# A change to a kernel

A Trainium2 kernel in Tile for eight cores. Each change is traced through the code before it is run; then its result is given, and at the end why.

## The inputs

From the reference program:

~~~python
kernel_name = 'mk_prb_d2_jaxref_r4_730af6'
~~~

The reference program's inputs, by name, type and shape, before any split over the cores:

~~~text
L0_attn_x: bfloat16 [1, 4096, 256]
L0_attn_W_q: bfloat16 [256, 256]
L0_attn_W_k: bfloat16 [256, 256]
L0_attn_W_v: bfloat16 [256, 256]
L0_attn_W_g: bfloat16 [256, 256]
L0_attn_W_o: bfloat16 [256, 256]
L0_attn_log_decay: bfloat16 [256]
L0_ffn_expert_sel: bfloat16 [16, 256]
L0_ffn_keys: bfloat16 [16, 256, 128]
L0_ffn_values: bfloat16 [16, 128, 256]
L1_attn_Wg: bfloat16 [4, 256, 256]
L1_attn_bg: bfloat16 [4, 256]
L1_attn_Wv: bfloat16 [4, 256, 256]
L1_attn_bv: bfloat16 [4, 256]
L1_attn_Wd: bfloat16 [4, 256, 256]
L1_attn_bd: bfloat16 [4, 256]
L1_attn_gate_W: bfloat16 [256, 4]
L1_ffn_gate_w: bfloat16 [8, 256]
L1_ffn_gate_b: bfloat16 [8]
L1_ffn_expert_bias: bfloat16 [8]
L1_ffn_w1: bfloat16 [8, 256, 1024]
L1_ffn_b1: bfloat16 [8, 1024]
L1_ffn_w2: bfloat16 [8, 1024, 256]
L1_ffn_b2: bfloat16 [8, 256]
~~~

## The kernel

This version passes the check below.

~~~python
from contextlib import ExitStack
import concourse.bass as bass
import concourse.tile as tile
from concourse import mybir
from concourse.libnrt import PhysicalAddress
from concourse.replica_groups import get_dma_mask_from_physical, logical_to_physical_core_id
BF = mybir.dt.bfloat16
F32 = mybir.dt.float32
F16 = mybir.dt.float16
I32 = mybir.dt.int32
A = mybir.AluOpType
ACT = mybir.ActivationFunctionType
AX = mybir.AxisListType
NT = 4
NB = 15
NS = NB * 64
PAIRS = [range(b, min(b + 2, NB)) for b in range(0, NB, 2)]
class Pinned:
    on = False
    def __init__(self, tc, engine):
        self.tc, self.engine = tc, engine
    def __getattr__(self, name):
        call = getattr(self.engine, name)
        def pinned(*args, **kw):
            ins = call(*args, **kw)
            return self.tc.keep_in_program_order(ins) if Pinned.on else ins
        return pinned
GROUPS = [list(range(8))]
def input_shard_spec():
    return {"L0_attn_x": (None, ("core_a", "core_b", "hbm"), None)}
def kernel(tc, ins, outs):
    nc = tc.nc
    ins = {k: v[:] for k, v in ins.items()}
    out = outs[0]
    Pinned.on = False
    PE, DVE, AC = (Pinned(tc, e) for e in (nc.tensor, nc.vector, nc.scalar))
    x_in = ins["L0_attn_x"]
    pid = nc.vector.partition_id()
    with ExitStack() as st:
        cp = st.enter_context(tc.sbuf_pool(name="const", bufs=1))
        wp = st.enter_context(tc.sbuf_pool(name="work", bufs=1))
        sp = st.enter_context(tc.sbuf_pool(name="stream", bufs=3))
        zp = st.enter_context(tc.sbuf_pool(name="zs", bufs=5))
        dp = st.enter_context(tc.tile_pool(name="dram", bufs=1, space=bass.MemoryType.DRAM))
        pm = st.enter_context(tc.psum_pool(name="pm", bufs=4))
        pa = st.enter_context(tc.psum_pool(name="pa", bufs=1))
        ps = st.enter_context(tc.psum_pool(name="ps", bufs=2))
        def sb(shape, dt, name, pool=wp, tag=None):
            return pool.tile(shape, dt, name=name, tag=tag or name)
        def mm(o, l, r, start, stop):
            return PE.matmul(o, l, r, start=start, stop=stop, skip_group_check=True)
        def after(later, earlier, kind=mybir.DependencyClass.NoSync):
            tc.add_manual_dep(later.ins, earlier.ins.name, mybir.DependencyInfo(kind, mybir.DependencyReason.DATA), reason="queue order")
        x = sb([128, NT, 256], BF, "x")
        xr = x_in[0].rearrange("(j p) d -> p j d", p=128)
        nc.sync.dma_start(out=x[:, 0:2], in_=xr[:, 0:2])
        nc.scalar.dma_start(out=x[:, 2:4], in_=xr[:, 2:4])
        W5 = sb([128, 5, 2, 256], BF, "W5", cp)
        w5 = {}
        for i, n in enumerate(("q", "k", "g", "v", "o")):
            src = ins["L0_attn_W_" + n]
            w5[n] = W5[:, i]
            nc.sync.dma_start(out=w5[n], in_=src.rearrange("(o p) d -> p o d", p=128) if n == "o" else src.rearrange("(p o) d -> p o d", o=2))
        sm24 = sb([24, 256], BF, "sm24", cp)
        nc.scalar.dma_start(out=sm24[0:16, :], in_=ins["L0_ffn_expert_sel"])
        nc.scalar.dma_start(out=sm24[16:24, :], in_=ins["L1_ffn_gate_w"])
        ld = sb([128, 1], BF, "ld", cp)
        nc.scalar.dma_start(out=ld[:], in_=ins["L0_attn_log_decay"][0:1].partition_broadcast(128))
        keys = sb([128, 16, 2, 128], BF, "keys", tag="T4a")
        for q in range(2):
            nc.sync.dma_start(out=keys[:, q * 8:(q + 1) * 8], in_=ins["L0_ffn_keys"][q * 8:(q + 1) * 8].rearrange("e (p k) h -> p e k h", k=2))
        vals = sb([128, 16, 256], BF, "vals", tag="T4b")
        def load_vals(q):
            return nc.sync.dma_start(out=vals[:, q * 8:(q + 1) * 8], in_=ins["L0_ffn_values"][q * 8:(q + 1) * 8].rearrange("e h v -> h e v"))
        load_vals(0)
        ones = sb([128, 128], BF, "ones", cp)
        nc.vector.memset(ones[:], 1.0)
        mhalf = sb([128, NT], F32, "mhalf", cp)
        nc.vector.memset(mhalf[:], -0.5)
        warm = sb([128, 1], F32, "warm", cp)
        nc.scalar.activation(out=warm[:], in_=mhalf[:, 0:1], func=ACT.Sigmoid)
        pw = ps.tile([128, 4, 128], F32, name="pt")
        for i in range(8):
            mm(pw[:], ones[:], ones[:].unsqueeze(1).broadcast_to([128, 4, 128]), start=True, stop=True)
        ident = sb([128, 128], BF, "ident", cp)
        nc.gpsimd.affine_select(out=ident[:], in_=ones[:], pattern=[[1, 128]], compare_op=A.is_equal, fill=0.0, base=0, channel_multiplier=-1)
        class LN:
            def __init__(self, src, name):
                self.src = src
                self.last = None
                self.xn = sb([128, NT, 256], BF, name + "xn")
                self.xT = sb([128, 2, 512], BF, name + "xT")
                self.mv = sb([128, NT, 2], F32, name + "mv")
                self.rs = sb([128, NT], F32, name + "rs")
            def stats(self, js):
                for j in js:
                    st6 = sp.tile([128, 6], F32, name="st6")
                    bn = nc.vector.bn_stats(out=st6[:], in_=self.src[:, j])
                    if j == js[0] and self.last is not None:
                        after(bn, self.last)
                    nc.vector.bn_aggr(out=self.mv[:, j], in_=st6[:])
                s = slice(js[0], js[-1] + 1)
                self.last = nc.vector.tensor_scalar(out=self.rs[:, s], in0=self.mv[:, s, 1], scalar1=1e-5, scalar2=None, op0=A.add)
                nc.gpsimd.tensor_tensor(out=self.rs[:, s], in0=self.rs[:, s], in1=mhalf[:, s], op=A.pow)
            def norm(self, js, copy):
                for j in js:
                    nc.vector.tensor_scalar(out=self.xn[:, j], in0=self.src[:, j], scalar1=self.mv[:, j, 0:1], scalar2=self.rs[:, j:j + 1], op0=A.subtract, op1=A.mult)
                n = len(js)
                ptt = ps.tile([128, 2, n, 128], BF, name="pt")
                for i, j in enumerate(js):
                    for k in range(2):
                        nc.tensor.transpose(ptt[:, k, i], self.xn[:, j, k::2], ident[:])
                return copy(out=self.xT[:, :, js[0] * 128:(js[-1] + 1) * 128], in_=ptt[:].rearrange("p k j t -> p k (j t)"))
        smT = sb([128, 2, 24], BF, "smT", cp)
        pt = ps.tile([128, 2, 24], BF, name="pt")
        for k in range(2):
            nc.tensor.transpose(pt[:, k], sm24[:, k::2], ident[0:24, 0:24])
        nc.scalar.copy(out=smT[:], in_=pt[:])
        Msb = sb([128, 2, 256], BF, "Msb", cp)
        pM = pm.tile([128, 2, 256], F32, name="mm")
        for d1 in range(2):
            for o in range(2):
                mm(pM[:, d1], w5["q"][:, o, d1::2], w5["k"][:, o], start=(d1 == 0 and o == 0), stop=(d1 == 1 and o == 1))
        nc.scalar.copy(out=Msb[:], in_=pM[:])
        ln1 = LN(x, "a")
        for js in ((0, 1), (2, 3)):
            ln1.stats(js)
        ln1.norm((0, 1), nc.scalar.copy)
        last_x = ln1.norm((2, 3), nc.vector.tensor_copy)
        xT = ln1.xT
        wT = {}
        for n in ("v", "g", "o"):
            t = sb([128, 2, 256], BF, "wT_" + n, cp)
            pt = pa.tile([128, 2, 256], BF, name="pt_" + n, tag="acc1" if n == "g" else "acc0")
            for o in range(2):
                for k in range(2):
                    nc.tensor.transpose(pt[:, k, o * 128:(o + 1) * 128], w5[n][:, o, k::2], ident[:])
            (nc.scalar.copy if n == "g" else nc.vector.tensor_copy)(out=t[:], in_=pt[:])
            wT[n] = t
        m01 = sb([128, 128], BF, "m01", cp)
        nc.gpsimd.affine_select(out=m01[:], in_=ones[:], pattern=[[1, 128]], compare_op=A.is_ge, fill=0.0, base=0, channel_multiplier=-1)
        nc.gpsimd.affine_select(out=m01[:], in_=m01[:], pattern=[[-32, 4], [0, 32]], compare_op=A.is_ge, fill=0.0, base=0, channel_multiplier=1)
        dec = sb([128, 1], F32, "dec", cp)
        nc.scalar.activation(out=dec[:], in_=ld[:], func=ACT.Sigmoid)
        dmask = sb([128, 128], F32, "dmask", cp)
        dstep = sb([128, 128], F32, "dstep", cp)
        ds_ = nc.vector.tensor_scalar(out=dstep[:], in0=m01[:], scalar1=dec[:], scalar2=None, op0=A.mult)
        after(ds_, last_x)
        nc.vector.tensor_tensor_scan(out=dmask[:], data0=dstep[:], data1=ident[:], initial=0.0, op0=A.mult, op1=A.add)
        U = sb([128, 128], BF, "U", cp)
        nc.gpsimd.affine_select(out=U[:], in_=ones[:], pattern=[[1, 128]], compare_op=A.is_ge, fill=0.0, base=-1, channel_multiplier=-1)
        def iota(shape, dt, name, pattern, base, cm):
            t = sb(shape, dt, name, cp)
            nc.gpsimd.iota(t[:], pattern=pattern, base=base, channel_multiplier=cm, allow_small_or_imprecise_dtypes=True)
            return t
        iot = iota([128, NS], F16, "iot", [[1, NS]], 0, 0)
        k64 = iota([128, 7], F32, "k64", [[64, 7]], 64, 0)
        e64 = iota([128, 8], F32, "e64", [[64, 8]], 0, 0)
        eb = iota([128, 8], F32, "eb", [[-64, 8]], 448, 0)
        sidx = iota([128, 8], F32, "sidx", [[128, 8]], 0, 1)
        bidx = iota([128, 8], F32, "bidx", [[1, 8]], 0, 0)
        rsel = sb([128, 8, 9], BF, "rsel", cp)
        nc.gpsimd.affine_select(out=rsel[:], in_=ones[:, 0:72].rearrange("p (r i) -> p r i", i=9), pattern=[[1, 8], [-1, 9]], compare_op=A.is_equal, fill=0.0, base=0, channel_multiplier=0)
        rev = iota([128, 8], F32, "rev", [[-1, 8]], 8, 0)
        id16 = sb([128, 128], F16, "id16", cp)
        nc.gpsimd.tensor_copy(out=id16[:], in_=ident[:])
        f8 = sb([64, 8], F32, "f8", cp)
        f8_ = nc.vector.tensor_reduce(out=f8[:], in_=ident[0:64, 0:64].rearrange("p (e f) -> p f e", e=8), axis=AX.X, op=A.add)
        e8 = sb([64, 8], F32, "e8", cp)
        e8_ = nc.vector.tensor_reduce(out=e8[:], in_=ident[0:64, 0:64].rearrange("p (e f) -> p e f", e=8), axis=AX.X, op=A.add)
        nc.vector.tensor_tensor(out=e8[:], in0=e8[:], in1=bidx[0:64], op=A.mult)
        after(f8_, ds_)
        after(e8_, f8_)
        mysel = sb([128, 9], BF, "mysel", cp)
        my_ = nc.vector.tensor_copy(out=mysel[:], in_=rsel[:].rearrange("p r i -> p (r i)")[:, bass.ds(pid * 9, 9)])
        after(my_, e8_)
        pdv = sb([64, 1], F32, "pdv", cp)
        nc.vector.tensor_reduce(out=pdv[:], in_=e8[:], axis=AX.X, op=A.add)
        b24 = sb([24, 128], BF, "b24", cp)
        for i, n in enumerate(("bg", "bv", "bd")):
            nc.gpsimd.dma_start(out=b24[i * 8:(i + 1) * 8, :], in_=ins["L1_attn_" + n].rearrange("m (h p) -> (m h) p", p=128))
        b1n = sb([128, 128], BF, "b1n", cp)
        nc.gpsimd.memset(b1n[64:128], 0.0)
        nc.gpsimd.dma_start(out=b1n[0:64], in_=ins["L1_ffn_b1"].rearrange("e (f p) -> (e f) p", p=128))
        y = sb([128, 8, 256], BF, "y")
        nc.gpsimd.memset(y[64:128, 7], 0.0)
        nc.gpsimd.dma_start(out=y[64:72, 7], in_=ins["L1_ffn_b2"])
        gW = sb([128, 2, 4], BF, "gW", cp)
        nc.gpsimd.dma_start(out=gW[:], in_=ins["L1_attn_gate_W"].rearrange("(p k) m -> p k m", k=2))
        gb = sb([128, 2, 8], BF, "gb", cp)
        nc.gpsimd.dma_start(out=gb[:, 0], in_=ins["L1_ffn_gate_b"].partition_broadcast(128))
        nc.gpsimd.dma_start(out=gb[:, 1], in_=ins["L1_ffn_expert_bias"].partition_broadcast(128))
        gbs = sb([128, 12], F32, "gbs", cp)
        nc.gpsimd.memset(gbs[:, 8:12], 0.0)
        nc.gpsimd.tensor_tensor(out=gbs[:, 0:8], in0=gb[:, 0], in1=gb[:, 1], op=A.add)
        bT = sb([128, 88], F32, "bT", cp)
        r1 = sb([128, NT, 256], F32, "r1")
        for j in range(NT):
            nc.gpsimd.tensor_scalar(out=r1[:, j], in0=x[:, j], scalar1=ln1.mv[:, j, 0:1], scalar2=ln1.rs[:, j:j + 1], op0=A.subtract, op1=A.mult)
            nc.gpsimd.tensor_tensor(out=r1[:, j], in0=r1[:, j], in1=x[:, j], op=A.add)
        selT = sb([16, 512], BF, "selT")
        p = pm.tile([128, 512], F32, name="mm")
        for k in range(2):
            mm(p[0:16, :], smT[:, k, 0:16], xT[:, k], start=(k == 0), stop=(k == 1))
        nc.scalar.activation(out=selT[:], in_=p[0:16, :], func=ACT.Sigmoid)
        wa = {}
        for n in ("Wg", "Wv", "Wd"):
            wa[n] = sb([128, 4, 2, 256], BF, "a" + n, cp)
        def load_wa(m2, names=("Wg", "Wv", "Wd")):
            return [nc.sync.dma_start(out=wa[n][:, m2 * 2:m2 * 2 + 2], in_=ins["L1_attn_" + n][m2 * 2:m2 * 2 + 2].rearrange("m (p k) e -> p m k e", k=2)) for n in names]
        selb = [sb([128, 8, 512], BF, f"selb{i}", tag=("T10", "S0")[i]) for i in range(2)]
        sel_d = dp.tile([16, 512], BF, name="sel_d")
        to_sel = nc.sync.dma_start(out=sel_d[:], in_=selT[:])
        after(load_vals(1), to_sel)
        for q in range(4):
            last_sel = nc.sync.dma_start(out=selb[q // 2][:, q % 2 * 4:q % 2 * 4 + 4], in_=sel_d[q * 4:(q + 1) * 4, :].flatten().partition_broadcast(128))
        def after_sel(d):
            after(d, last_sel)
        for d in load_wa(0) + load_wa(1):
            after_sel(d)
        w1 = sb([128, 8, 2, 1024], BF, "w1", cp)
        w2 = sb([128, 8, 8, 256], BF, "w2", cp)
        for e in range(0, 8, 2):
            after_sel(nc.sync.dma_start(out=w1[:, e:e + 2], in_=ins["L1_ffn_w1"][e:e + 2].rearrange("e (p k) f -> p e k f", k=2)))
            after_sel(nc.sync.dma_start(out=w2[:, e:e + 2], in_=ins["L1_ffn_w2"][e:e + 2].rearrange("e (f p) d -> p e f d", p=128)))
        YT = sb([128, 2, 512], BF, "YT")
        gate = sb([128, 2, 512], BF, "gate")
        for o in range(2):
            p = pm.tile([128, 512], F32, name="mm")
            for k in range(2):
                mm(p[:], Msb[:, k, o::2], xT[:, k], start=(k == 0), stop=(k == 1))
            (nc.vector.tensor_copy if o else nc.scalar.copy)(out=YT[:, o], in_=p[:])
        V = sb([128, NT, 256], BF, "V")
        for j2 in range(2):
            p = pm.tile([128, 2, 256], F32, name="mm")
            for j in range(2):
                for k in range(2):
                    jj = j2 * 2 + j
                    mm(p[:, j], xT[:, k, jj * 128:(jj + 1) * 128], wT["v"][:, k], start=(j == 0 and k == 0), stop=(j == 1 and k == 1))
            nc.vector.tensor_copy(out=V[:, j2 * 2:j2 * 2 + 2], in_=p[:])
        for o in range(2):
            p = pm.tile([128, 512], F32, name="mm")
            for k in range(2):
                mm(p[:], wT["g"][:, k, o * 128:(o + 1) * 128], xT[:, k], start=(k == 0), stop=(k == 1))
            nc.scalar.activation(out=gate[:, o], in_=p[:], func=ACT.Sigmoid)
        ST = sb([128, NT, 128], BF, "ST")
        p = pm.tile([128, NT, 128], F32, name="mm")
        for j in range(NT):
            for k in range(2):
                mm(p[:, j], xT[:, k, j * 128:(j + 1) * 128], YT[:, k, j * 128:(j + 1) * 128], start=(j == 0 and k == 0), stop=(j == NT - 1 and k == 1))
        nc.vector.tensor_tensor(out=ST[:], in0=p[:], in1=dmask[:].unsqueeze(1).broadcast_to([128, NT, 128]), op=A.mult)
        acc = [pa.tile([128, 2, 256], F32, name=f"acc{i}") for i in range(2)]
        scT = sb([128, 16, 512], BF, "scT", tag="T2")
        x1 = sb([128, NT, 256], F32, "x1")
        ln2 = LN(x1, "b")
        xT2 = ln2.xT
        def scores(hf, groups=range(8)):
            ts = slice(hf * 256, hf * 256 + 256)
            for e2 in groups:
                p = pm.tile([128, 2, 256], F32, name="mm")
                for i in range(2):
                    for k in range(2):
                        mm(p[:, i], keys[:, e2 * 2 + i, k], xT[:, k, ts], start=(i == 0 and k == 0), stop=(i == 1 and k == 1))
                o = scT[:, e2 * 2:e2 * 2 + 2, ts]
                sl = selb[e2 // 4][:, e2 % 4 * 2:e2 % 4 * 2 + 2, ts]
                if e2 % 2 or (hf == 0 and e2 < 4):
                    nc.scalar.activation(out=o, in_=p[:], func=ACT.Relu)
                    nc.vector.tensor_tensor(out=o, in0=o, in1=sl, op=A.mult)
                else:
                    nc.vector.scalar_tensor_tensor(out=o, in0=p[:], scalar=0.0, in1=sl, op0=A.max, op1=A.mult)
        def val(j):
            for o in range(2):
                mm(acc[j // 2][:, j % 2], gO[:, o, j * 128:(j + 1) * 128], wT["o"][:, o], start=(j % 2 == 0 and o == 0), stop=False)
            for e in range(16):
                last = mm(acc[j // 2][:, j % 2], scT[:, e, j * 128:(j + 1) * 128], vals[:, e], start=False, stop=(e == 15))
            return last
        def resid(j):
            nc.vector.tensor_tensor(out=x1[:, j], in0=acc[j // 2][:, j % 2], in1=r1[:, j], op=A.add)
        def ln2_of(j):
            resid(j)
            ln2.stats((j,))
            ln2.norm((j,), nc.scalar.copy)
        scores(0, range(2))
        gO = sb([128, 2, 512], BF, "gO")
        for o in range(2):
            p = pm.tile([128, NT, 128], F32, name="mm")
            for j in range(NT):
                mm(p[:, j], V[:, j, o * 128:(o + 1) * 128], ST[:, j], start=(j == 0), stop=(j == NT - 1))
            nc.vector.tensor_tensor(out=gO[:, o], in0=p[:].rearrange("p j t -> p (j t)"), in1=gate[:, o], op=A.mult)
        scores(0, range(2, 8))
        for j in range(2):
            v_ = val(j)
            if j == 0:
                first_val = v_
            ln2_of(j)
        pt = ps.tile([128, 88], BF, name="pt")
        btr = nc.tensor.transpose(pt[:, 0:24], b24[:], ident[0:24, 0:24])
        after(btr, first_val)
        nc.tensor.transpose(pt[:, 24:88], b1n[0:64], ident[0:64, 0:64])
        nc.scalar.copy(out=bT[:], in_=pt[:])
        scores(1)
        for j in range(2, 4):
            val(j)
            ln2_of(j)
        xn2 = ln2.xn
        hA = sb([128, 2, 8, 512], BF, "hA", tag="T2")
        hs, Ac = hA[:, 0], hA[:, 1]
        snd = sb([128, 2, 8], F32, "snd")
        rcv = sb([128, 8, 16], F32, "rcv")
        SRC = (("Wg", ACT.Sigmoid), ("Wv", ACT.Tanh), ("Wd", ACT.Sigmoid))
        Z = [None] * 8
        def gate_v(c, lo, hi):
            zg, zv, _, xs = (t[:, lo:hi] for t in Z[c])
            (nc.gpsimd if 0 < c < 4 else DVE).tensor_tensor(out=xs, in0=zg, in1=zv, op=A.mult)
        def proj(c, lo, hi):
            m, h = c // 2, c % 2
            if Z[c] is None:
                Z[c] = [zp.tile([128, 512], F32 if n == "Wd" else BF, name="z" + n, bufs=5 if n == "Wd" else 4) for n, _ in SRC] + [zp.tile([128, 512], BF, name="xs")]
            n_ = hi - lo
            fit = 512 // n_
            banks = [pm.tile([128, 512], F32, name="mm") for _ in range(0, 3, fit)]
            pz = [banks[i // fit][:, i % fit * n_:(i % fit + 1) * n_] for i in range(3)]
            for i, (n, f) in enumerate(SRC):
                first, last = i % fit == 0, i % fit == fit - 1 or i == 2
                for k in range(2):
                    mm(pz[i], wa[n][:, m, k, h * 128:(h + 1) * 128], xT2[:, k, lo:hi], start=(k == 0 and first), stop=(k == 1 and last))
            for i, (n, f) in enumerate(SRC):
                AC.activation(out=Z[c][i][:, lo:hi], in_=pz[i], func=f, bias=bT[:, i * 8 + c:i * 8 + c + 1])
            if c < 4:
                gate_v(c, lo, hi)
            a = Z[c][2][:, lo:hi]
            if c < 4:
                (nc.gpsimd if c else DVE).tensor_scalar(out=a, in0=a, scalar1=0.998, scalar2=0.001, op0=A.mult, op1=A.add)
            else:
                AC.activation(out=a, in_=a, func=ACT.Copy, scale=0.998, bias=0.001)
        def scan_h(c, lo=0, hi=512):
            return DVE.tensor_tensor_scan(out=hs[:, c, lo:hi], data0=Z[c][2][:, lo:hi], data1=Z[c][3][:, lo:hi], initial=hs[:, c, lo - 1:lo] if lo else 0.0, op0=A.mult, op1=A.add)
        def scan_a(c):
            DVE.tensor_tensor_scan(out=Ac[:, c], data0=Z[c][2][:], data1=Z[c][2][:], initial=1.0, op0=A.mult, op1=A.bypass)
        def scan(c):
            scan_h(c)
            scan_a(c)
        def tails(c):
            return (nc.gpsimd if c < 6 else DVE).tensor_copy(out=snd[:, :, c], in_=hA[:, :, c, 511])
        def weigh(c):
            e = nc.gpsimd if c < 7 else DVE
            for i in range(2):
                e.tensor_tensor(out=hA[:, i, c], in0=hA[:, i, c], in1=combb[:, c // 2], op=A.mult)
        def add_up(c):
            e = nc.gpsimd if c < 6 else DVE
            e.tensor_tensor(out=hs[:, c], in0=hs[:, c], in1=hs[:, c - 2], op=A.add)
        for c in range(2):
            proj(c, 0, 384)
        scan_h(0, 0, 384)
        lg = sb([128, NT, 12], F32, "lg")
        p = pa.tile([128, NT, 12], F32, name="plg", tag="acc0")
        for j in range(NT):
            for k in range(2):
                mm(p[:, j, 0:8], xT2[:, k, j * 128:(j + 1) * 128], smT[:, k, 16:24], start=(j == 0 and k == 0), stop=False)
                mm(p[:, j, 8:12], xT2[:, k, j * 128:(j + 1) * 128], gW[:, k], start=False, stop=(j == NT - 1 and k == 1))
        nc.vector.tensor_tensor(out=lg[:], in0=p[:], in1=gbs[:].unsqueeze(1).broadcast_to([128, NT, 12]), op=A.add)
        def top1(v, n, name):
            mx = sb([128, NT], F32, name + "mx")
            c = sb([128, NT, n], F32, name + "c")
            m2 = sb([128, NT], F32, name + "m2")
            hot = sb([128, NT, n], BF if n == 8 else F32, name + "h")
            def b(t):
                return t[:].unsqueeze(2).broadcast_to([128, NT, n])
            nc.vector.tensor_reduce(out=mx[:], in_=v, axis=AX.X, op=A.max)
            nc.vector.tensor_tensor(out=c[:], in0=v, in1=b(mx), op=A.is_equal)
            nc.vector.tensor_tensor(out=c[:], in0=c[:], in1=rev[:, 8 - n:8].unsqueeze(1).broadcast_to([128, NT, n]), op=A.mult)
            nc.vector.tensor_reduce(out=m2[:], in_=c[:], axis=AX.X, op=A.max)
            nc.vector.tensor_tensor(out=hot[:], in0=c[:], in1=b(m2), op=A.is_equal)
            return mx, hot
        _, oh = top1(lg[:, :, 0:8], 8, "oh")
        pr = pa.tile([128, NT + 1, 8], F32, name="prk", tag="acc1")
        seq = []
        for j in range(NT):
            seq += [(j, ones, i) for i in range(j)] + [(j, U, j)]
        seq += [(NT, ones, i) for i in range(NT)]
        for n, (j, l, i) in enumerate(seq):
            mm(pr[:, j], l[:], oh[:, i], start=(n == 0), stop=(n == len(seq) - 1))
        rk = sb([128, NT + 1, 8], F32, "rk")
        nc.vector.tensor_copy(out=rk[:], in_=pr[:])
        ge = sb([128, 8, 7], F32, "ge")
        nc.vector.tensor_tensor(out=ge[:], in0=rk[:, NT].unsqueeze(2).broadcast_to([128, 8, 7]), in1=k64[:].unsqueeze(1).broadcast_to([128, 8, 7]), op=A.is_gt)
        ob = sb([128, 8], F32, "ob")
        nc.vector.tensor_reduce(out=ob[:], in_=ge[:], axis=AX.X, op=A.add)
        c0 = sb([128, 8], F32, "c0")
        nc.vector.scalar_tensor_tensor(out=c0[:], in0=ob[:], scalar=-64.0, in1=eb[:], op0=A.mult, op1=A.add)
        oi = sb([128, 8], F32, "oi")
        nc.vector.tensor_tensor_scan(out=oi[:], data0=ob[:], data1=ob[:], initial=0.0, op0=A.add, op1=A.bypass)
        ovr = sb([128, NT, 8], F32, "ovr")
        nc.vector.scalar_tensor_tensor(out=ovr[:], in0=rk[:, 0:NT], scalar=64.0, in1=oh[:], op0=A.is_ge, op1=A.mult)
        rke = sb([128, NT, 8], F32, "rke")
        nc.gpsimd.tensor_tensor(out=rke[:], in0=rk[:, 0:NT], in1=e64[:].unsqueeze(1).broadcast_to([128, NT, 8]), op=A.add)
        nc.gpsimd.tensor_tensor(out=rke[:], in0=rke[:], in1=oh[:], op=A.mult)
        le = sb([64, 7, 8], F32, "le")
        nc.vector.tensor_tensor(out=le[:], in0=oi[0:64].unsqueeze(1).broadcast_to([64, 7, 8]), in1=bidx[0:64, 0:7].unsqueeze(2).broadcast_to([64, 7, 8]), op=A.is_le)
        ef = sb([64, 7], F32, "ef")
        ef_ = nc.vector.tensor_reduce(out=ef[:], in_=le[:], axis=AX.X, op=A.add)
        eidx = sb([1, 7], I32, "eidx")
        nc.vector.tensor_scalar(out=eidx[:], in0=ef[0:1], scalar1=7.0, scalar2=None, op0=A.min)
        cst = sb([128, 8], F32, "cst")
        cst_ = nc.vector.scalar_tensor_tensor(out=cst[:], in0=oi[:], scalar=64.0, in1=c0[:], op0=A.mult, op1=A.add)
        def b8(t):
            return t[:].unsqueeze(1).broadcast_to([128, NT, 8])
        po = sb([128, NT, 8], F32, "po")
        po_ = nc.vector.tensor_tensor(out=po[:], in0=ovr[:], in1=b8(cst), op=A.mult)
        base = sb([128, NT], F32, "base")
        base_ = nc.vector.tensor_reduce(out=base[:], in_=rke[:], axis=AX.X, op=A.add)
        after(base_, po_)
        after(ef_, po_)
        pos = sb([128, NT], F32, "pos")
        nc.vector.tensor_reduce(out=pos[:], in_=po[:], axis=AX.X, op=A.add)
        nc.vector.tensor_tensor(out=pos[:], in0=pos[:], in1=base[:], op=A.add)
        pos16 = sb([128, NT], F16, "pos16")
        nc.gpsimd.tensor_copy(out=pos16[:], in_=pos[:])
        P = []
        for j in range(NT):
            t = sb([128, NS], BF, f"P{j}", tag=("YT", "gate", "V", "gO")[j])
            last_P = nc.vector.tensor_scalar(out=t[:], in0=iot[:], scalar1=pos[:, j:j + 1], scalar2=None, op0=A.is_equal)
            P.append(t)
        W = [None] * NB
        ovb = sb([128, 7, 8], F32, "ovb")
        for e in range(8):
            W[e] = (w1[:, e], w2[:, e], bT[:, 24 + e * 8:32 + e * 8], e * 64)
        stags = ["T4a", "T4b", "S0"]
        def load_overflow(b, hold=None):
            rv = nc.sync.value_load(eidx[0:1, b:b + 1], min_val=0, max_val=7)
            if b < 3:
                sg = sb([128, 4096], BF, f"sg{b}", tag=stags[b])
                a1 = sg[:, 0:2048].rearrange("p (k f) -> p k f", k=2)
                a2 = sg[:, 2048:4096].rearrange("p (f d) -> p f d", f=8)
            else:
                a1, a2 = w1[:, b - 3], w2[:, b - 3]
            nc.sync.dma_start(out=a1, in_=ins["L1_ffn_w1"][bass.ds(rv, 1)].rearrange("o (p k) f -> p (o k) f", k=2))
            d = nc.sync.dma_start(out=a2, in_=ins["L1_ffn_w2"][bass.ds(rv, 1)].rearrange("o (f p) d -> p (o f) d", p=128))
            if hold is not None:
                after(d, hold, mybir.DependencyClass.Sync)
            W[8 + b] = (a1, a2, ovb[:, b], 512 + b * 64)
        for b in range(3):
            load_overflow(b)
        g4 = lg[:, :, 8:12]
        t1, h1 = top1(g4, 4, "g1")
        g4b = sb([128, NT, 4], F32, "g4b")
        nc.vector.scalar_tensor_tensor(out=g4b[:], in0=h1[:], scalar=-3e38, in1=g4, op0=A.mult, op1=A.add)
        t2, h2 = top1(g4b[:], 4, "g2")
        dlt = sb([128, NT], F32, "dlt")
        wA = sb([128, NT], F32, "wA")
        wB = sb([128, NT], F32, "wB")
        nc.vector.tensor_tensor(out=dlt[:], in0=t1[:], in1=t2[:], op=A.subtract)
        nc.scalar.activation(out=wA[:], in_=dlt[:], func=ACT.Sigmoid)
        nc.scalar.activation(out=wB[:], in_=dlt[:], func=ACT.Sigmoid, scale=-1.0)
        comb = sb([128, NT, 4], BF, "comb")
        nc.vector.tensor_tensor(out=h1[:], in0=h1[:], in1=wA[:].unsqueeze(2).broadcast_to([128, NT, 4]), op=A.mult)
        nc.vector.tensor_tensor(out=h2[:], in0=h2[:], in1=wB[:].unsqueeze(2).broadcast_to([128, NT, 4]), op=A.mult)
        nc.vector.tensor_tensor(out=comb[:], in0=h1[:], in1=h2[:], op=A.add)
        for c in (2, 0, 1, 3, 4):
            proj(c, 0 if c > 1 else 384, 512)
        ev = [sb([128, 8, 256], BF, f"ev{j}", cp, tag=("aWg", "aWv", "aWd", "W5")[j]) for j in range(NT)]
        car = sb([128, 3, 8, 9], F32, "car")
        DVE.memset(car[:, 0:2], 0.0)
        cin = sb([128, 8], F32, "cin")
        dg = sb([128, 8, 128], BF, "dg", tag="axn")
        def open_exchange():
            return st.enter_context(tc.collective(replica_groups=GROUPS, shared_outs=[rcv[:]] + [t[:] for t in ev], sems=1 + NT))
        def carries():
            cc.remote_dma_broadcast_einops(rcv[:], snd[:].rearrange("p i c -> p (i c)"), remote_sem=cc.sems[0], repeat="R p f -> S p R f")
            cc.wait_inc(cc.sems[0], 16, acquire=[rcv[:]])
        def carry_in(fill):
            fill = iter(fill)
            for i in range(2):
                DVE.tensor_copy(out=car[:, 1 - i, :, 1:9], in_=rcv[:, :, i * 8:i * 8 + 8].rearrange("p r c -> p c r"))
            next(fill)()
            cf = [car[:, i].rearrange("p c r -> p (c r)") for i in range(3)]
            DVE.tensor_tensor_scan(out=cf[2], data0=cf[0], data1=cf[1], initial=0.0, op0=A.mult, op1=A.add)
            next(fill)()
            DVE.tensor_tensor(out=car[:, 2], in0=car[:, 2], in1=mysel[:].unsqueeze(1).broadcast_to([128, 8, 9]), op=A.mult)
            next(fill)()
            DVE.tensor_reduce(out=cin[:], in_=car[:, 2], axis=AX.X, op=A.add)
            next(fill)()
            for c in range(8):
                if c % 3 < 2:
                    DVE.tensor_scalar(out=dg[:, c], in0=ident[:], scalar1=cin[:, c:c + 1], scalar2=None, op0=A.mult)
                else:
                    AC.activation(out=dg[:, c], in_=ident[:], func=ACT.Copy, scale=cin[:, c:c + 1])
        xg = [sb([128, NS], BF, f"xg{k}", tag=("x", "axT")[k]) for k in range(2)]
        def gather(lo, hi):
            for k in range(2):
                p = pm.tile([128, 512], F32, name="mm")
                for j in range(NT):
                    mm(p[:, 0:hi - lo], xn2[:, j, k::2], P[j][:, lo:hi], start=(j == 0), stop=(j == NT - 1))
                AC.copy(out=xg[k][:, lo:hi], in_=p[:, 0:hi - lo])
        def up(b, bias_on_pe=False):
            a1, a2, bias, lo = W[b]
            ph = pm.tile([128, 8, 64], F32, name="mm")
            for f in range(8):
                for k in range(2):
                    mm(ph[:, f], a1[:, k, f * 128:(f + 1) * 128], xg[k][:, lo:lo + 64], start=(f == 0 and k == 0), stop=(f == 7 and k == 1 and not bias_on_pe))
            hT = sp.tile([128, 8, 64], BF, name="hT", bufs=6)
            if bias_on_pe:
                pick = ident[:, b * 8:b * 8 + 8] if b < 8 else bsel[:, b - 8]
                mm(ph[:], b1n[:], pick.unsqueeze(2).broadcast_to([128, 8, 64]), start=False, stop=True)
                AC.activation(out=hT[:], in_=ph[:], func=ACT.Relu)
            else:
                hb = sp.tile([128, 8, 64], BF, name="hb")
                DVE.tensor_tensor(out=hb[:], in0=ph[:], in1=bias.unsqueeze(2).broadcast_to([128, 8, 64]), op=A.add)
                AC.activation(out=hT[:], in_=hb[:], func=ACT.Relu)
            return hT
        def down(s_, hts):
            py = ps.tile([128, 256], F32, name="pt")
            for f in range(8):
                for i, hT in enumerate(hts):
                    mm(py[i * 64:(i + 1) * 64], hT[:, f], W[PAIRS[s_][i]][1][:, f], start=(f == 0), stop=(f == 7))
            n = 64 * len(hts)
            AC.copy(out=y[0:n, s_], in_=py[0:n])
        eh = sb([64, 7], F32, "eh")
        eh_ = DVE.tensor_scalar(out=eh[:], in0=ef[:], scalar1=pdv[:], scalar2=None, op0=A.is_equal)
        after(eh_, last_P)
        bsel = sb([128, 7, 8], BF, "bsel")
        nc.gpsimd.memset(bsel[64:128], 0.0)
        DVE.tensor_tensor(out=bsel[0:64], in0=eh[:].unsqueeze(2).broadcast_to([64, 7, 8]), in1=f8[:].unsqueeze(1).broadcast_to([64, 7, 8]), op=A.mult)
        PT = sb([128, 8, 512], BF, "PT", tag="T10")
        nc.gpsimd.memset(PT[64:128, 7], 0.0)
        pt = ps.tile([128, 512], BF, name="pt")
        for j in range(NT):
            PE.transpose(pt[64:72, j * 128:(j + 1) * 128], oh[:, j], ident[:])
        AC.copy(out=PT[64:72, 7], in_=pt[64:72])
        posb = sb([128, 512], F16, "posb", tag="ST")
        def pos_rows():
            pb = pa.tile([128, NT, 128], F32, name="ppos", tag="acc1")
            for j in range(NT):
                mm(pb[:, j], pos16[:, j:j + 1].broadcast_to([128, 128]), id16[:], start=(j == 0), stop=(j == NT - 1))
            AC.copy(out=posb[:], in_=pb[:].rearrange("p j t -> p (j t)"))
        combb = sb([128, 4, 512], BF, "combb", tag="r1")
        def comb_rows(m):
            p = pa.tile([128, NT, 128], F32, name=f"pcb{m}", tag=f"acc{m % 2}")
            for j in range(NT):
                mm(p[:, j], comb[:, j, m:m + 1].broadcast_to([128, 128]), ident[:], start=(j == 0), stop=(j == NT - 1))
            AC.copy(out=combb[:, m], in_=p[:].rearrange("p j t -> p (j t)"))
        def place(s_):
            n = 64 * len(PAIRS[s_])
            DVE.tensor_scalar(out=PT[0:n, s_], in0=posb[0:n], scalar1=sidx[0:n, s_:s_ + 1], scalar2=None, op0=A.is_equal)
        def tok(j):
            return slice(j * 128, (j + 1) * 128), acc2[j % 2][:, j // 2]
        def add_hs(j, c):
            ts, o = tok(j)
            mm(o[:, c % 2 * 128:(c % 2 + 1) * 128], hs[:, c, ts], ident[:], start=False, stop=False)
        def add_carry(j, c):
            ts, o = tok(j)
            mm(o[:, c % 2 * 128:(c % 2 + 1) * 128], Ac[:, c, ts], dg[:, c], start=False, stop=False)
        def scatter(j, s_, stop=False):
            ts, o = tok(j)
            mm(o, PT[:, s_, ts], y[:, s_], start=(j < 2 and s_ == 0), stop=stop)
        def pair(s_):
            down(s_, [H[b] for b in PAIRS[s_]])
        H = {}
        Pinned.on = True
        after(scan_h(0, 384, 512), last_P)
        scan_a(0)
        comb_rows(0)
        gather(0, 512)
        pos_rows()
        tails(0)
        weigh(0)
        gather(512, NS)
        scan(1)
        tails(1)
        weigh(1)
        scan_h(2)
        H[0] = up(0)
        H[1] = up(1)
        scan_a(2)
        scan_h(3)
        comb_rows(1)
        for s_ in range(4):
            c = 2 + s_
            if s_ < 3:
                proj(5 + s_, 0, 512)
            tails(c)
            weigh(c)
            add_up(c)
            if s_ == 3:
                H[10] = up(10, True)
            pair(s_)
            if s_ < 2:
                load_overflow(3 + 2 * s_)
                if s_ == 0:
                    load_overflow(4)
            H[2 * s_ + 2] = up(2 * s_ + 2)
            H[2 * s_ + 3] = up(2 * s_ + 3)
            if s_ == 0:
                pbs = pa.tile([128, 7, 8], F32, name="pbs", tag="acc0")
                mm(pbs[:], b1n[:], bsel[:], start=True, stop=True)
                AC.copy(out=ovb[:], in_=pbs[:])
            elif s_ < 3:
                comb_rows(s_ + 1)
            gate_v(4 + s_, 0, 512)
            scan_a(3 + s_)
            scan_h(4 + s_)
        cc = open_exchange()
        acc2 = [pa.tile([128, 2, 256], F32, name=f"acc{i}") for i in range(2)]
        tails(6)
        weigh(6)
        H[11] = up(11, True)
        pair(4)
        scan_a(7)
        snd_ = tails(7)
        carries()
        load_overflow(6, snd_)
        H[12] = up(12, True)
        H[13] = up(13, True)
        pair(5)
        for s_ in range(6):
            place(s_)
        weigh(7)
        pair(6)
        H[14] = up(14, True)
        carry_in([lambda: place(6), lambda: place(7), lambda: add_up(6), lambda: add_up(7)])
        for j in range(2):
            for s_ in range(6):
                scatter(j, s_)
        for c in (6, 7):
            for j in range(NT):
                add_hs(j, c)
        pair(7)
        for j in range(NT):
            ts, o = tok(j)
            for s_ in range(0 if j >= 2 else 6, 7):
                scatter(j, s_)
            for c in range(8):
                add_carry(j, c)
            scatter(j, 7, j >= 2)
            DVE.tensor_tensor(out=ev[j][:, 0], in0=o, in1=x1[:, j], op=A.add)
        outr = out[0].rearrange("(r j p) d -> j p r d", r=8, p=128)
        for arm in tc.SwitchCoreId([mybir.EngineType.Pool, mybir.EngineType.SP]):
            r = arm.logical % 8
            first = arm.logical - r
            phys = [logical_to_physical_core_id(first + q, arm.node_id_4) for q in range(8)]
            masks = [get_dma_mask_from_physical(ph, phys[0]) for ph in phys]
            if r:
                pa_ = PhysicalAddress.from_phys(phys[0], node_id=arm.node_id_4)
                for j in range(NT):
                    cc.remote_dma(ev[j][:, r], ev[j][:, 0], remote_sem=cc.sems[1 + j], pid=pa_.pnc, routing_id=pa_.rid, dma_engine_mask=masks[r])
            else:
                for j in range(NT):
                    cc.wait_inc(cc.sems[1 + j], sum(m.bit_count() for m in masks[1:]), acquire=[ev[j][:, 1:8]])
                def store(j, lo, hi):
                    nc.sync.dma_start(out=outr[j][:, lo:hi], in_=ev[j][:, lo:hi])
                store(0, 0, 1)
                for j in range(NT):
                    if j + 1 < NT:
                        store(j + 1, 0, 1)
                    store(j, 1, 8)
~~~

## The check

Each version is built for the chip and then run in the instruction-level simulator with its race detector on. The run must end, and the outputs must be finite and agree with the reference within bounds. A version can fail by a data race, a semaphore race, a deadlock, NaN or inf, wrong values, a read of memory that it has not written, or a refusal by the build. The simulator fills memory that was never written with NaN and refuses most reads of bytes that still belong to an earlier tile. Tile gives a tile its slot at its first write; tiles of one tag take their slots in the order in which the code first writes them, while other ready work may be reordered; a deadlock over slots is found when the kernel is built. The race detector takes semaphore waits and drains, with what follows from them, as order. Queue order serves between TensorE's matmuls and transposes, except in the row-tile case below; on another engine it does not order a compute instruction's write after an earlier compute instruction's read, whatever the distance. It also counts as data races, when nothing orders them, two engines on one PSUM bank and 32-partition quadrant, reads included; two matmuls from different row tiles of one tiling mode into one bank and quadrant; and two Pool instructions in which different Q7 cores both read or both write the same 16 partitions, the cores being counted from each operand's start partition. A wait on an engine's compute instruction covers its earlier compute instructions. Most reads of SBUF or PSUM bytes last written under another tensor's name are refused, padding included.

## Change 1, to the kernel above

~~~diff
--- before.py
+++ after.py
@@ -111,10 +111,11 @@
                     for k in range(2):
                         nc.tensor.transpose(ptt[:, k, i], self.xn[:, j, k::2], ident[:])
                 return copy(out=self.xT[:, :, js[0] * 128:(js[-1] + 1) * 128], in_=ptt[:].rearrange("p k j t -> p k (j t)"))
-        smT = sb([128, 2, 24], BF, "smT", cp)
-        pt = ps.tile([128, 2, 24], BF, name="pt")
+        smT = sb([128, 2, 136], BF, "smT", cp)
+        pt = ps.tile([128, 2, 136], F32, name="pt")
         for k in range(2):
-            nc.tensor.transpose(pt[:, k], sm24[:, k::2], ident[0:24, 0:24])
+            mm(pt[:, k, 0:128], sm24[:, k::2], ident[0:24, 0:16].unsqueeze(1).broadcast_to([24, 8, 16]), start=(k == 0), stop=False)
+            mm(pt[:, k, 128:136], sm24[:, k::2], ident[0:24, 16:24], start=False, stop=(k == 1))
         nc.scalar.copy(out=smT[:], in_=pt[:])
         Msb = sb([128, 2, 256], BF, "Msb", cp)
         pM = pm.tile([128, 2, 256], F32, name="mm")
@@ -198,22 +199,24 @@
         for j in range(NT):
             nc.gpsimd.tensor_scalar(out=r1[:, j], in0=x[:, j], scalar1=ln1.mv[:, j, 0:1], scalar2=ln1.rs[:, j:j + 1], op0=A.subtract, op1=A.mult)
             nc.gpsimd.tensor_tensor(out=r1[:, j], in0=r1[:, j], in1=x[:, j], op=A.add)
-        selT = sb([16, 512], BF, "selT")
+        selT = sb([128, 512], BF, "selT")
         p = pm.tile([128, 512], F32, name="mm")
         for k in range(2):
-            mm(p[0:16, :], smT[:, k, 0:16], xT[:, k], start=(k == 0), stop=(k == 1))
-        nc.scalar.activation(out=selT[:], in_=p[0:16, :], func=ACT.Sigmoid)
+            mm(p[:], smT[:, k, 0:128], xT[:, k], start=(k == 0), stop=(k == 1))
+        nc.scalar.activation(out=selT[:], in_=p[:], func=ACT.Sigmoid)
         wa = {}
         for n in ("Wg", "Wv", "Wd"):
             wa[n] = sb([128, 4, 2, 256], BF, "a" + n, cp)
         def load_wa(m2, names=("Wg", "Wv", "Wd")):
             return [nc.sync.dma_start(out=wa[n][:, m2 * 2:m2 * 2 + 2], in_=ins["L1_attn_" + n][m2 * 2:m2 * 2 + 2].rearrange("m (p k) e -> p m k e", k=2)) for n in names]
         selb = [sb([128, 8, 512], BF, f"selb{i}", tag=("T10", "S0")[i]) for i in range(2)]
-        sel_d = dp.tile([16, 512], BF, name="sel_d")
-        to_sel = nc.sync.dma_start(out=sel_d[:], in_=selT[:])
+        sel_d = dp.tile([8, 512], BF, name="sel_d")
+        to_sel = nc.sync.dma_start(out=sel_d[:], in_=selT[8:16, :])
         after(load_vals(1), to_sel)
-        for q in range(4):
-            last_sel = nc.sync.dma_start(out=selb[q // 2][:, q % 2 * 4:q % 2 * 4 + 4], in_=sel_d[q * 4:(q + 1) * 4, :].flatten().partition_broadcast(128))
+        for q in range(2):
+            last_sel = nc.sync.dma_start(out=selb[1][:, q * 4:q * 4 + 4], in_=sel_d[q * 4:(q + 1) * 4, :].flatten().partition_broadcast(128))
+        for e in range(8):
+            nc.vector.stream_shuffle(out=selb[0][:, e].bitcast(F32), in_=selT[:].bitcast(F32), mask=[e] * 32)
         def after_sel(d):
             after(d, last_sel)
         for d in load_wa(0) + load_wa(1):
@@ -237,7 +240,7 @@
                 for k in range(2):
                     jj = j2 * 2 + j
                     mm(p[:, j], xT[:, k, jj * 128:(jj + 1) * 128], wT["v"][:, k], start=(j == 0 and k == 0), stop=(j == 1 and k == 1))
-            nc.vector.tensor_copy(out=V[:, j2 * 2:j2 * 2 + 2], in_=p[:])
+            nc.scalar.copy(out=V[:, j2 * 2:j2 * 2 + 2], in_=p[:])
         for o in range(2):
             p = pm.tile([128, 512], F32, name="mm")
             for k in range(2):
@@ -356,7 +359,7 @@
         p = pa.tile([128, NT, 12], F32, name="plg", tag="acc0")
         for j in range(NT):
             for k in range(2):
-                mm(p[:, j, 0:8], xT2[:, k, j * 128:(j + 1) * 128], smT[:, k, 16:24], start=(j == 0 and k == 0), stop=False)
+                mm(p[:, j, 0:8], xT2[:, k, j * 128:(j + 1) * 128], smT[:, k, 128:136], start=(j == 0 and k == 0), stop=False)
                 mm(p[:, j, 8:12], xT2[:, k, j * 128:(j + 1) * 128], gW[:, k], start=False, stop=(j == NT - 1 and k == 1))
         nc.vector.tensor_tensor(out=lg[:], in0=p[:], in1=gbs[:].unsqueeze(1).broadcast_to([128, NT, 12]), op=A.add)
         def top1(v, n, name):
~~~

### Trace

**Step 1. Hunks in diff order.**
- smT/pt: `smT` grows from `[128, 2, 24]` to `[128, 2, 136]` BF; `pt` (pool `ps`, tag "pt") becomes F32. Two transposes become four matmuls against `ident`.
- selT: grows from 16 to 128 partitions; `p` (pool `pm`, tag "mm") is now written and read in full.
- sel_d: shrinks to `[8, 512]`; the broadcast loop falls from four DMAs to two, filling `selb[1]` only. `selb[0]` (tag "T10") is filled by eight `nc.vector.stream_shuffle`.
- V: the evacuation moves from VectorE to ScalarE.
- Gate logits: the `smT` slice moves from `16:24` to `128:136`.

**Step 2. What do the four matmuls put into `pt`?** `mm(pt[:, k, 0:128], sm24[:, k::2], ident[0:24, 0:16].unsqueeze(1).broadcast_to([24, 8, 16]), ...)` has K=24, M=128, N=8·16=128. Column 16r+i gets the sum over p of sm24[p, 2d+k]·ident[p, i], which is sm24[i, 2d+k]. Column 0 is expert 0, column 17 (r=1) is expert 1, column 127 (r=7) is expert 15. The second matmul, N=8, picks rows 16..23, the gate rows DMAed by `sm24[16:24, :]`. Products are bf16 by 1.0 summed with zeros, so the later rounding to BF is exact.

**Step 3. Accumulation flags.** `pt` is 2·136·4 = 1088 bytes, inside one 2 KiB bank; `pw` in the same tag already takes a full 2048. k=0 opens with start=True; per the Trainium skill's PSUM page that clears the bits of the whole bank on the quadrants written, all four for M=128. The other three matmuls have start=False and disjoint columns: 128:136, then 136:264, then 264:272. Each finds its bits clear and overwrites. All 272 columns are written before `nc.scalar.copy(out=smT[:], in_=pt[:])`. All four read partitions 0..23, so they share one row tile, and queue order suffices between them.

**Step 4. Are the operands legal?** The output view is `[128, 128]` while the moving view is `[24, 8, 16]`. Element counts agree, and each operand carries its own step pattern. Other matmuls here give both sides one shape, so no printed line shows whether the builder insists on that; the Trainium skill does not say. This remains a small open risk. `ident` is written by the earlier `affine_select`, and its zero step is a legal element step.

**Step 5. The sel logits.** `mm(p[:], smT[:, k, 0:128], xT[:, k], ...)` has M=128, N=512, one bank, with start on k=0. Row m holds expert m mod 16. Sigmoid writes all 128 rows of `selT`. `selT[8:16, :]` is experts 8..15, since rows 8..15 are the r=0 copy.

**Step 6. Does `selb[1]` still hold the right experts?** q=0 writes slots 0..3 from `sel_d` rows 0..3, experts 8..11; q=1 writes slots 4..7 from rows 4..7, experts 12..15. In `scores`, `selb[e2 // 4][:, e2 % 4 * 2: ...]` for e2=4 reads slots 0,1 of `selb[1]` for experts 8,9. For e2=7 it reads slots 6,7, experts 14,15. The indices agree.

**Step 7. The shuffles.** `nc.vector.stream_shuffle(out=selb[0][:, e].bitcast(F32), in_=selT[:].bitcast(F32), mask=[e] * 32)` moves 256 fp32 words per partition. Taken as a 32-way permutation inside each quadrant, partition 32q+i gets row 32q+e, and (32q+e) mod 16 = e for e in 0..7. At e=0 rows 0, 32, 64, 96 all hold expert 0; at e=3 rows 3, 35, 67, 99 hold expert 3; at e=7 rows 7, 39, 71, 103 hold expert 7. Thus every partition of slot e holds expert e.

Could the fp32 view produce NaN? Its exponent comes from the odd bf16 element, a sigmoid no greater than 1.0 (0x3f80), so each word is finite. A same-dtype move changes no bits of a normal number. Rows start at multiples of 1024 bytes, so 4-byte alignment holds. Input and output both start at partition 0, and there is only one input.

**Step 8. Ordering and slots.** The shuffles read `selT` after ScalarE and write `selb[0]` before the DVE multiplies; these are ordinary tile accesses that Tile tracks, provided the bitcast keeps the tensor, which is the usual meaning of such a view. T10 is first written by `selb[0]`, then by `PT`'s memset after `scores`: code order is preserved. S0 is `selb[1]`, then `sg2`, as before. `last_sel` is still assigned, by q=1, and the held loads remain edges to an earlier DMA. The shuffles wait only on `selT`, whose chain is `smT`, `xT`, one "mm" bank and ScalarE; none of these waits on the shuffles. No cycle forms.

**Step 9. V on ScalarE and the gate slice.** ScalarE can read PSUM and write bf16 to SBUF; consumers of `V` are matmuls tracked by Tile. `smT[:, k, 128:136]` is the gate block from step 2. Apart from the `selT` matmuls of step 5, no other line reads `smT`.

**Step 10. Space, in bytes per partition with 32-byte rounding.** `selT` already took 1024 on every partition; only `smT` grows, 96 to 544, which is +448.
- const: small tiles, masks and biases through `bT` (with W5 and smT at 544) 16096, wa 12288, w1 and w2 65536: 93920.
- work: big tiles (x, T4a, T4b, LN, y, r1, selT, T10, S0, YT, gate, V, ST, T2, x1, gO) 82048, small tiles 4160: 86208.
- stream: 96 + 3072 + 6144 = 9312. zs: 4096 + 4096 + 10240 + 5120 = 23552.

The sum is 212992, exactly 208 KiB. The Trainium skill's SBUF page gives 224 KiB minus 16 KiB as about 208 KiB usable. The new total sits on that line rather than over it; any further unseen reservation of more than 0 bytes would tip it. The printed lines do not show one.

**Step 11. Weighing.** Values, indices, bits, slots and order all close. Two build risks remain: the exact space fit and the unequal matmul view shapes. The riskiest new access is the shuffle into `selb[0]`; `mask=[e] * 32` with the 16-row repeat in `smT[:, k, 0:128]` closes it. The forecast is a pass, with a build refusal as the main alternative.

Verdict before the run: it passes the check (chance of passing: 71 in 100).

### Result

The version was refused by the build.

~~~text
ValueError: Not enough space for pool "zs" with 23 kb per partition, max_allocated=0 in MemoryType.SB. There was 22.84375 kb per partition left
Pool allocated at kernel.py:59
~~~

## Trying a fix

The message gives pool "zs" a need of 23 kb, 23552 bytes per partition, and 22.84375 kb left, 23392 bytes: it is 160 short. Step 10 counts the same 23552 but takes the whole sum of 212992 as fitting. The line `smT = sb([128, 2, 136], BF, "smT", cp)` set this off: it adds 448 bytes to "const", where only 288 were free. Its 128 repeated columns cost 512 bytes for the whole kernel, yet only the `selT` matmuls read them; the gate logits need eight columns. A repair has to free at least 160 bytes. Placing the repeated columns in tag "T2", whose `scT` is first written later in `scores`, frees 512 without touching the repeat, the shuffles or any buffer count.

~~~diff
--- before.py
+++ after.py
@@ -112,10 +112,12 @@
                         nc.tensor.transpose(ptt[:, k, i], self.xn[:, j, k::2], ident[:])
                 return copy(out=self.xT[:, :, js[0] * 128:(js[-1] + 1) * 128], in_=ptt[:].rearrange("p k j t -> p k (j t)"))
-        smT = sb([128, 2, 136], BF, "smT", cp)
+        smR = sb([128, 2, 128], BF, "smR", tag="T2")
+        smT = sb([128, 2, 8], BF, "smT", cp)
         pt = ps.tile([128, 2, 136], F32, name="pt")
         for k in range(2):
             mm(pt[:, k, 0:128], sm24[:, k::2], ident[0:24, 0:16].unsqueeze(1).broadcast_to([24, 8, 16]), start=(k == 0), stop=False)
             mm(pt[:, k, 128:136], sm24[:, k::2], ident[0:24, 16:24], start=False, stop=(k == 1))
-        nc.scalar.copy(out=smT[:], in_=pt[:])
+        nc.scalar.copy(out=smR[:], in_=pt[:, :, 0:128])
+        nc.scalar.copy(out=smT[:], in_=pt[:, :, 128:136])
         Msb = sb([128, 2, 256], BF, "Msb", cp)
         pM = pm.tile([128, 2, 256], F32, name="mm")
@@ -203,5 +205,5 @@
         p = pm.tile([128, 512], F32, name="mm")
         for k in range(2):
-            mm(p[:], smT[:, k, 0:128], xT[:, k], start=(k == 0), stop=(k == 1))
+            mm(p[:], smR[:, k], xT[:, k], start=(k == 0), stop=(k == 1))
         nc.scalar.activation(out=selT[:], in_=p[:], func=ACT.Sigmoid)
         wa = {}
@@ -360,5 +362,5 @@
         for j in range(NT):
             for k in range(2):
-                mm(p[:, j, 0:8], xT2[:, k, j * 128:(j + 1) * 128], smT[:, k, 128:136], start=(j == 0 and k == 0), stop=False)
+                mm(p[:, j, 0:8], xT2[:, k, j * 128:(j + 1) * 128], smT[:, k], start=(j == 0 and k == 0), stop=False)
                 mm(p[:, j, 8:12], xT2[:, k, j * 128:(j + 1) * 128], gW[:, k], start=False, stop=(j == NT - 1 and k == 1))
         nc.vector.tensor_tensor(out=lg[:], in0=p[:], in1=gbs[:].unsqueeze(1).broadcast_to([128, NT, 12]), op=A.add)
~~~

`smT` falls from 544 to 32 bytes and `smR` lives inside the larger T2 slot, so the total drops 512 and the shortfall of 160 becomes 352 spare. T2 is first written by `smR`, then `scT`, then `hA`, in code order. `scT` waits for the two `selT` matmuls, which wait on nothing of `scT`. The remaining risk is a fault hidden so far, in the unequal matmul views or in the shuffles' bitcast. Chance of passing: 80 in 100.

The patched version passed the check.

The run confirms the space fit, the T2 order `smR`, `scT`, `hA`, and that nothing hidden by the first fault fails this check; the patched version was not run on a chip. The patch cures the shortage and keeps the whole change. It adds one ScalarE copy, and makes the first write of `scT` wait for the `selT` matmuls that read `smR`. The printed code shows no other place that needs mending.

## Why change 1 failed

The rule comes from the message: the last SBUF pool must fit the bytes that the earlier pools leave. No other SBUF tile of the change grows in bytes per partition, because a tile with fewer partitions still reserves its bytes on all 128, so `selT` already cost 1024. What protected the passing kernel was slack of 288 bytes, with an `smT` of 96.

On a chip. The build refuses this version, so no program exists and nothing reaches a chip.

The trace in hindsight. Step 10 went wrong, in its conclusion and not its sum. Recounted, const 93920, work 86208, stream 9312 and zs 23552 do give 212992. It then set that against "exactly 208 KiB" and decided the total "sits on that line rather than over it", although the SBUF page gives only "≈208 KiB usable". By the same count the space available was 212832, 160 bytes below 208 KiB; what takes those bytes is not shown.

The step itself wrote that any further reservation "would tip it", then closed on none being printed. Before the run, the code showed a demand rising from 212544, known to fit, to 212992, with zero margin under an approximate limit. Step 11 listed that risk first among the build risks and still forecast a pass.

The other doubt, step 4's unequal matmul views, is settled for this check: the patched version keeps them, builds and passes.

To carry over. When a change enlarges a tile in a kernel whose SBUF total lands within a few hundred bytes of the roughly 208 KiB usable, treat that limit as approximate and a zero margin as a likely refusal. Before a run, a total no larger than that of a version known to build can be relied on to fit.
